# A change to a kernel

A Trainium2 kernel in raw Bass. Each change is traced through the code before it is run; then its result is given, and at the end why.

## The inputs

From the reference program:

~~~python
kernel_name = 'mk_conv_attn_hybrid_d2_conv_nchw256_r2_1ec99b'
~~~

The reference program's inputs, by name, type and shape:

~~~text
x: float32 [32, 128, 32, 32]
L0_conv_Wq: float32 [128, 128]
L0_conv_bq: float32 [128]
L0_conv_Wk: float32 [128, 128]
L0_conv_bk: float32 [128]
L0_conv_Wv: float32 [128, 128]
L0_conv_bv: float32 [128]
L1_attn_in_proj_w: float32 [2, 512, 128]
L1_attn_conv_w: float32 [2, 256, 4]
L1_attn_conv_b: float32 [2, 256]
L1_attn_x_proj_w: float32 [2, 48, 256]
L1_attn_dt_proj_w: float32 [2, 256, 16]
L1_attn_dt_proj_b: float32 [2, 256]
L1_attn_A_log: float32 [2, 256, 16]
L1_attn_Dp: float32 [2, 256]
L1_attn_out_proj_w: float32 [2, 128, 256]
L1_attn_ln_g: float32 [128]
L1_attn_ln_b: float32 [128]
L1_attn_w1: float32 [256, 128]
L1_attn_b1: float32 [256]
L1_attn_w2: float32 [128, 256]
L1_attn_b2: float32 [128]
L1_ffn_attention_mask: float32 [8, 1, 1, 2048]
L1_ffn_wr: float32 [128, 1]
L1_ffn_br: float32 [1]
L1_ffn_w1: float32 [128, 512]
L1_ffn_b1: float32 [512]
L1_ffn_w2: float32 [512, 128]
L1_ffn_b2: float32 [128]
~~~

## The kernel

This version passes the check below. Parts that the changes do not touch are left out, as marked.

~~~python
import concourse.bass as bass
from concourse import mybir
from contextlib import ExitStack
import numpy as np
def conv_attn_mamba_mod_kernel(nc, I, out):
    fp32 = mybir.dt.float32
    bf16 = mybir.dt.bfloat16
    ALU = mybir.AluOpType
    ACT = mybir.ActivationFunctionType
    AX = mybir.AxisListType
    B, C, T = I["x"].shape
    P = 128
    NB = T // P
    BANK = 512
    NCH = T // BANK
    QB = BANK // P
    DIRS, DI, KCONV = I["conv_w"].shape
    NH = DI // P
    DS = I["A_log"].shape[2]
    DR = I["dt_proj_w"].shape[2]
    HM = I["w1"].shape[1] // P
    HF = I["f_w1"].shape[1] // P
    PAD = KCONV - 1
# ... lines 24 to 28 left out
    QUARTERS = DIRS * NCH
    ALL = QUARTERS * DS
    QUAD = 32
    XROWS = 2 * QUAD
    CAR = 4
    HCOLS = BANK + CAR * DS
# ... lines 35 to 108 stand in the diff
    with ctx:
        def sb(name, shape, dtype=fp32):
            return ctx.enter_context(nc.sbuf_tensor(name, shape, dtype))
# ... lines 112 to 118 left out
        ones_row = sb("ones_row", [1, P])
        wq = sb("wq", [C, C])
        wk = sb("wk", [C, C])
# ... lines 122 to 125 left out
        w_z = sb("w_z", [C, DIRS, DI])
        w_conv = sb("w_conv", [C, DIRS, KCONV, DI])
        conv_b = sb("conv_b", [P, DIRS, NH])
        w_rows = sb("w_rows", [P, DIRS, NH, XROWS])
# ... lines 130 to 136 left out
        w1 = sb("w1", [C, HM * P])
        b1 = sb("b1", [P, HM])
        w2 = sb("w2", [P, HM, C])
        b2_rows = sb("b2_rows", [P, C])
        wr = sb("wr", [C, 1])
        wr_cols = sb("wr_cols", [C, P])
        br = sb("br", [P, 1])
        f_w1 = sb("f_w1", [C, HF * P])
        f_b1 = sb("f_b1", [P, HF])
        f_w2 = sb("f_w2", [P, HF, C])
        f_b2 = sb("f_b2", [1, C])
        minus_half = sb("minus_half", [P, NB])
        x_in = sb("x_in", [C, T])
        q = sb("q", [C, T])
        k_all = sb("k_all", [C, T])
# ... lines 152 to 154 left out
        probs_t = sb("probs_t", [P, NB, P])
# ... lines 156 to 166 left out
        xc = sb("xc", [P, QUARTERS, NH, BANK])
# ... lines 168 to 184 left out
        hid = sb("hid", [P, HF, T])
# ... lines 186 to 190 left out
        def by_block(tile):
            return tile.rearrange("p (b c) -> p b c", c=C)
        m_normed, n2 = by_block(tile_a[:, :]), by_block(tile_a[:, :])
        n2c, out_s = tile_b[:, :], tile_b[:, :]
        h1 = hid[:, HM, :]
# ... lines 196 to 199 left out
        ps = ctx.enter_context(nc.psum_tensor("ps", [P, 8, BANK], fp32))
        def banks(n):
            return ps[:, n:n + 2, :].rearrange("p b c -> p (b c)")
        def blocks(n):
            return by_block(banks(n))
        def cols(c):
            return slice(c * BANK, (c + 1) * BANK)
# ... lines 207 to 264 left out
        q_made, k_made, v_made = sem("q_made"), sem("k_made"), sem("v_made")
        q_kept, k_kept, v_kept = sem("q_kept"), sem("k_kept"), sem("v_kept")
        scores_made, max_made, probs_made = sem("scores_made"), sem("max_made"), sem("probs_made")
        probs_turned, probs_kept = sem("probs_turned"), sem("probs_kept")
        attn_made, rinv_made, t1_made = sem("attn_made"), sem("rinv_made"), sem("t1_made")
# ... lines 270 to 277 left out
        xc_made, xc_kept = sem("xc_made"), sem("xc_kept")
        rows_made, rows_kept, c_stored = sem("rows_made"), sem("rows_kept"), sem("c_stored")
# ... lines 280 to 283 left out
        z_made, z_kept = sem("z_made"), sem("z_kept")
        y_turned, y_skip, y_gated = sem("y_turned"), sem("y_skip"), sem("y_gated")
        m_made, m_kept = sem("m_made"), sem("m_kept")
# ... lines 287 to 289 left out
        g_made, y_made, y_kept = sem("g_made"), sem("y_made"), sem("y_kept")
        mt_made, b2_added = sem("mt_made"), sem("b2_added")
        hid1_made, hid1_kept, hid1_leaky = sem("hid1_made"), sem("hid1_kept"), sem("hid1_leaky")
        mlp_made, t2_made, base_made = sem("mlp_made"), sem("t2_made"), sem("base_made")
        w_made, w_row_kept, w_turned, w_col_kept = (sem(n) for n in ("w_made", "w_row_kept", "w_turned", "w_col_kept"))
        counted, summed, w_kept_made = sem("counted"), sem("summed"), sem("w_kept_made")
        hid2_made, hid2_kept, ffn_made, t3_made = (sem(n) for n in ("hid2_made", "hid2_kept", "ffn_made", "t3_made"))
        out_turned, out_kept = sem("out_turned"), sem("out_kept")
        def split(n):
            k, s = divmod(n, DS)
            return k % QUARTERS // NCH, k % NCH, k % 2, s
# ... lines 301 to 308 stand in the diff
            def att(i):
                return Y if i % 2 and not now else X
            def prep(k, per, amount):
                return per * prepared.index(k) + amount
            def closing(k, per, amount):
                return per * closed.index(k) + amount
            def gates(k, per, amount):
                return per * k + amount
            after = ALL + LEAD if nxt else ALL
            with nc.Block() as block:
                @block.sync
                def _(sp):
                    def load_c(n):
                        k, s = divmod(n, DS)
                        if s == 0 and n:
                            sp.wait_ge(c_stored, prep(k - 1, 16, 16))
                        if now and (n >= RING or last and n == RING - 1):
# ... lines 326 to 347 stand in the diff
                        if step < end_step and step + RING < (ALL + AHEAD if nxt else ALL):
                            load_c(step + RING)
                    if nxt and not now:
                        for n in range(AHEAD):
                            load_c(ALL + n)
                    if now:
                        sp.wait_ge(t1_moved, 16)
                    for n in range(RING if now else AHEAD if nxt else 0):
                        sp.wait_ge(c_loaded[n], 16 * (1 if not now else ALL // RING - (n < AHEAD and not nxt)))
# ... lines 357 to 359 left out
                def _(pe):
                    def mm(o, a, b, first=True, last=True):
                        return nc.tensor.matmul(o, a, b, start=first, stop=last)
# ... lines 363 to 366 left out
                    def turn_ub(n, half):
                        if half == 0 and now:
                            if n >= LEAD:
                                pe.wait_ge(ub_made, n - LEAD + 1)
                                pe.wait_ge(ub_made_pool, n - LEAD + 1)
                        elif half == 0:
                            pe.wait_ge(ub_made, n - ALL + 1)
                            pe.wait_ge(ub_made_pool, n - ALL + 1)
                        if now:
                            pe.wait_ge(h_made, NH * (n - 1) + half + 1)
# ... lines 377 to 408 stand in the diff
                        return t
                    def turn_y(k):
                        pe.wait_ge(y_kept, k + left)
                        if k:
                            pe.wait_ge(u_kept, prep(k - 1, 1, 1))
                        for half in range(NH):
# ... lines 415 to 437 stand in the diff
                        for part in due(AT_CONV[k], at):
                            half, tap = divmod(part, KCONV)
                            if part == 0 and k == QUARTERS - 1:
                                pe.wait_ge(ln_kept[0], 1)
                            if tap == 0 and k in closed:
                                pe.wait_ge(y_skip, closing(k, NH, half + 1))
                                if k == 0 and half == 1:
                                    pe.wait_ge(m_kept, closing(0, 1, 1))
                            t = mm(ps[:, Y + half, :], w_conv[:, r, tap, half * P:(half + 1) * P], tokens(r, tap, c),
# ... lines 447 to 460 stand in the diff
                                pe.wait_ge(m_kept, closing(k, 1, 1))
                            elif k < QUARTERS - 1:
                                pe.wait_ge(z_kept, gates(k, NH, NH))
                            for b in range(QB):
                                t = nc.tensor.transpose(ps[:, Y + 1, b * QUAD:(b + 1) * QUAD],
                                                        rows[0:QUAD, b * P:(b + 1) * P], ident[0:QUAD, 0:QUAD])
                            t.then_inc(b_made, 1)
                        if at == AT_DT[k]:
                            pe.wait_ge(rows_kept, prep(k, 1, 1))
# ... lines 470 to 474 left out
                        if at == AT_UT[k]:
                            pe.wait_ge(u_made, prep(k, 1, 1))
# ... lines 477 to 481 left out
                    def finish_last(at):
                        if at == LN_TURN[1]:
                            pe.wait_ge(ln_made[1], NB)
# ... lines 485 to 539 stand in the diff
                            turn_blocks(res, X).then_inc(out_turned, 1)
                    def attend_next(at):
                        if at == AT_XT:
                            pe.wait_ge(x_loaded, 16)
# ... lines 544 to 582 stand in the diff
                                pe.wait_ge(z_kept, gates(QUARTERS - 1, NH, NH))
                            if last:
                                pe.wait_ge(t2_made, 1)
                            turn_blocks(x_tok, X).then_inc(ln_turned[0], 1)
                    def aside(at):
                        for k in closed:
                            close(at, k)
# ... lines 590 to 614 stand in the diff
                                turn_ub(ALL, half)
                @block.scalar
                def _(act):
                    other_tables = [True]
                    def exp_tables():
                        if other_tables[0]:
                            nc.scalar.preload_act_table_set("natural_log_exp_and_others")
                        other_tables[0] = False
                    def decay(n, half):
                        r, c, slot, s = split(n)
                        if s == 0 and n >= DS:
                            act.wait_ge(dt_kept, prep(n // DS - 1, NH, half + 1))
                        if now:
                            act.wait_ge(h_made, NH * (n - 2) + half + 1)
                        exp_tables()
                        act.activation(da[:, n % 2, half, :], dt[:, slot, half, :], ACT.Exp,
                                       scale=a_neg[:, r, half, s:s + 1]).then_inc(da_made, 1)
                    def scale_u(n):
                        r, c, slot, s = split(n)
# ... lines 634 to 651 left out
                    def prepare(at, k):
                        r, slot, side = (k + 1) % QUARTERS // NCH, (k + 1) % QUARTERS, (k + 1) % 2
                        if at == AT_XC[k]:
# ... lines 655 to 659 left out
                            for half in range(NH):
                                act.wait_ge(xc_made, prep(k, NH, half + 1))
                                act.activation(xc[:, slot, half, :], ps[:, Y + half, :], ACT.Silu,
                                               bias=conv_b[:, r, half:half + 1]).then_inc(xc_kept, 1)
                        if at == AT_ROWKEEP[k]:
                            act.wait_ge(rows_made, prep(k, 1, 1))
                            if k and now:
                                act.wait_ge(dt_made, prep(k - 1, NH, NH))
                                act.wait_ge(c_stored, prep(k - 1, 16, 16))
                            act.activation(rows[:], ps[0:XROWS, Y, :], ACT.Copy).then_inc(rows_kept, 1)
                        if at == AT_DTEXP[k]:
# ... lines 671 to 676 stand in the diff
                        normalize(at, 1)
                        if at == LN_KEEP[1]:
                            act.wait_ge(ln_turned[1], 1)
                            act.activation(h1, banks(X), ACT.Identity, bias=ln_b[:], scale=ln_g[:]
                                           ).then_inc(ln_kept[1], 1)
                        for o in due(AT_HID1, at):
                            act.wait_ge(hid1_made, o + 1)
# ... lines 684 to 703 left out
                    def attend_next(at):
# ... lines 705 to 707 left out
                        if at == AT_KKEEP:
                            act.wait_ge(k_made, 1)
                            act.activation(k_all[:], banks(X), ACT.Identity, bias=bk[:]).then_inc(k_kept, 1)
                        if at == AT_VKEEP:
                            act.wait_ge(v_made, 1)
                            act.activation(v_tok[:], blocks(X), ACT.Copy).then_inc(v_kept, 1)
                        for i in due(at_exp, at):
                            exp_tables()
                            act.wait_ge(max_made, i + 1)
                            if i:
# ... lines 718 to 723 stand in the diff
                            act.activation(x_pad[:, PAD:PAD + T], banks(X), ACT.Copy).then_inc(ln_kept[0], 1)
                    def aside(at):
                        for k in prepared:
                            prepare(at, k)
                        if now:
                            for k in due(AT_ZKEEP, at):
                                if k == QUARTERS - 1 or last and k % NCH == 1:
# ... lines 731 to 739 stand in the diff
                            attend_next(at)
                        if last:
                            finish_last(at)
# ... lines 743 to 755 stand in the diff
                                scale_u(ALL + n)
                                for half in range(NH):
                                    decay(ALL + n, half)
                @block.gpsimd
                def _(pool):
                    def scale_u(n):
                        r, c, slot, s = split(n)
                        if s == 0 and n >= DS:
                            pool.wait_ge(u_kept, prep(n // DS - 1, 1, 1))
                            pool.wait_ge(b_kept, prep(n // DS - 1, 1, 1))
# ... lines 766 to 771 left out
                    def times_c(n):
                        r, c, slot, s = split(n)
# ... lines 774 to 783 left out
                    def inverse_deviation(n):
                        pool.wait_ge(ln_var[n], NB)
# ... lines 786 to 790 left out
                        pool.tensor_tensor(rstd[:, n, :], var_eps[:, n, :], minus_half[:], ALU.pow).then_inc(ln_eps[n], 1)
                        pool.wait_ge(ln_eps[n], 3)
                        pool.tensor_tensor(shift[:, n, :], shift[:, n, :], rstd[:, n, :], ALU.mult).then_inc(ln_rstd[n], 1)
# ... lines 794 to 838 stand in the diff
                @block.vector
                def _(dve):
                    def scan(n, half):
                        r, c, slot, s = split(n)
                        at = 0 if c else CAR * (DS - s)
                        if n >= LEAD:
                            dve.wait_ge(da_made, NH * (n - LEAD) + half + 1)
# ... lines 846 to 930 left out
                    def finish_last(at):
# ... lines 932 to 967 left out
                            dve.scalar_tensor_tensor(w_kept[:], heavier[:, 2, :], float(KEPT), w_col[:], ALU.is_lt, ALU.mult
                                                     ).then_inc(w_kept_made, 1)
                        for part in due(AT_T3, at):
# ... lines 971 to 977 stand in the diff
                    def attend_next(at):
                        if at == AT_XTOK:
                            dve.wait_ge(xt_made, 1)
                            dve.tensor_tensor(x_tok[:], blocks(X), bv_rows[:].unsqueeze(1).to_broadcast([P, NB, C]),
                                              ALU.add).then_inc(xt_kept, 1)
                        for i in due(at_max, at):
# ... lines 984 to 994 stand in the diff
                                dve.wait_ge(xt_kept, 1)
                                if now:
                                    dve.wait_ge(t1_moved, 16)
                            dve.wait_ge(rinv_made, i + 1)
                            dve.wait_ge(attn_made, i + 1)
# ... lines 1000 to 1002 left out
                    def aside(at):
                        for k in closed:
                            close(at, k)
                        for k in prepared:
                            prepare(at, k)
                        if nxt:
                            attend_next(at)
                        if last:
                            finish_last(at)
                    for n in range(end_step):
# ... lines 1013 to 1025 stand in the diff
        turn(-1, last=False, now=False, nxt=True)
        turn(0, last=False, now=True, nxt=True)
        with nc.Fori(1, B - 1) as image:
            turn(image, last=True, now=True, nxt=True)
        turn(B - 1, last=True, now=True, nxt=False)
        turn(B, last=True, now=False, nxt=False)
def kernel(**inputs):
# ... lines 1033 to 1036 left out
    P = 128
# ... lines 1038 to 1040 left out
    B, C, H, W = x.shape
    m = {k.removeprefix("L1_attn_"): v for k, v in a.items() if k.startswith("L1_attn_")}
    f = {k.removeprefix("L1_ffn_"): v for k, v in a.items() if k.startswith("L1_ffn_")}
    DIRS, DI, KCONV = m["conv_w"].shape
# ... lines 1045 to 1077 left out
~~~

## The check

Each version is built for the chip and then run in the instruction-level simulator with its race detector on. The run must end, and the outputs must be finite and agree with the reference within bounds. A version can fail by a data race, a semaphore race, a deadlock, NaN or inf, wrong values, a read of memory that it has not written, or a refusal by the build. The simulator fills memory that was never written with NaN and refuses most reads of bytes that still belong to an earlier tile.

## Change 1, to the kernel above

~~~diff
--- before.py
+++ after.py
@@ -35,74 +35,83 @@
     LEAD = 2
     RING = 4
     AHEAD = 2
+    SLOTS = 4
     DB, YA, Y, X = 0, 2, 4, 6
-    def each(h):
-        return tuple(2 * DS * k + h for k in range(QUARTERS))
-    AT_YT = (1, 34, 66, 98)
-    AT_SKIP = (5, 37, 66, 99)
-    STEP_GATE = ((3, 3), (18, 19), (33, 34), (50, 50))
+    AT_YT = (3, 68, 132, 196)
+    AT_SKIP = (11, 75, 132, 199)
+    AT_GATE = ((12, 12), (72, 76), (132, 136), (200, 200))
     AT_CONV = (
-        (5, 5, 7, 7, 9, 12, 12, 13), (37, 38, 39, 39, 41, 42, 44, 47), (66, 68, 68, 68, 70, 71, 72, 74), (102, 103, 103, 104, 106, 107, 107, 109))
-    AT_XC = (15, 46, 74, 110)
-    AT_Z = (15, 47, 76, 77)
-    AT_ZKEEP = (15, 47, 77, 78)
-    AT_ROWS = (16, 49, 79, 112)
-    AT_ROWKEEP = (18, 50, 83, 112)
-    AT_M = (8, 50, 81, 114)
-    AT_MKEEP = (10, 51, 83, 116)
-    AT_B = (18, 51, 87, 114)
-    AT_BKEEP = (20, 53, 87, 116)
-    AT_DT = (21, 52, 87, 116)
-    AT_DTCUT = (23, 55, 88, 118)
-    AT_DTEXP = (22, 54, 89, 119)
-    AT_DTMAX = (25, 56, 90, 120)
-    AT_U = (27, 58, 90, 121)
-    AT_UT = (26, 57, 90, 121)
-    AT_UKEEP = (28, 59, 92, 123)
-    STEP_CSTORE = (9, 28, 42, 54)
-    AT_XT, AT_XTOK = 1, 3
-    AT_Q, AT_QKEEP = 3, 6
-    AT_K, AT_KKEEP = 6, 7
-    AT_V, AT_VKEEP = 11, 11
-    AT_S = (12, 17, 24, 29, 35, 41, 47, 53)
-    AT_MAX = (14, 19, 25, 31, 37, 43, 49, 55)
-    AT_EXP = (14, 19, 27, 31, 37, 42, 48, 55)
-    AT_PT = (14, 20, 25, 31, 38, 44, 50, 55)
-    AT_PTKEEP = (17, 22, 27, 33, 39, 46, 51, 57)
-    AT_PV = (16, 21, 27, 33, 40, 45, 51, 59)
-    AT_T1 = (17, 23, 29, 35, 41, 47, 54, 61)
-    FIRST_S = tuple(12 + 5 * i for i in range(8))
-    FIRST_MAX = tuple(13 + 5 * i for i in range(8))
-    FIRST_EXP = tuple(13 + 5 * i for i in range(8))
-    FIRST_PT = tuple(17 + 5 * i for i in range(8))
-    FIRST_PTKEEP = tuple(18 + 5 * i for i in range(8))
-    FIRST_PV = tuple(18 + 5 * i for i in range(8))
-    FIRST_T1 = tuple(19 + 5 * i for i in range(8))
-    LN_STATS = {0: (38, 62), 1: (2, 12), 2: (78, 81)}
-    LN_AGGR = {0: (40, 62), 1: (2, 14), 2: (80, 81)}
-    STEP_LN = {0: 32, 1: 11, 2: 41}
-    LN_APPLY = {0: (67, 69), 1: (27, 27), 2: (85, 85)}
-    LN_TURN = {0: 85, 1: 61, 2: 88}
-    LN_KEEP = {0: 86, 1: 65, 2: 89}
-    STEP_MT = (7, 7)
-    STEP_B2 = (8, 9)
-    STEP_T1OLD = 5
-    AT_W1 = (66, 70)
-    AT_HID1 = (67, 73)
-    AT_LEAKY = (72, 75)
-    AT_W2 = (75, 76)
-    AT_T2 = 77
-    STEP_BASE = (43, 45)
-    AT_W, AT_WKEEP = 90, 90
-    AT_WTURN, AT_WCOL = 98, 99
-    AT_RANK = (100, 104, 104, 106, 108, 112, 112, 116)
-    AT_WK = 116
-    AT_HID = (99, 102, 103, 106)
-    AT_GELU = (98, 103, 105, 109)
-    AT_FFN = (109, 111, 115, 115)
-    AT_T3 = (117, 117)
-    AT_OUT, AT_OUTKEEP = 118, 123
-    STEP_STORE = 61
+        (11, 11, 15, 15, 19, 24, 24, 27), (75, 76, 79, 79, 83, 84, 88, 95), (132, 136, 136, 136, 140, 143, 144, 148), (204, 207, 207, 208, 212, 215, 215, 219))
+    AT_XC = (31, 92, 148, 220)
+    AT_Z = ((31, 31), (95, 95), (152, 152), (155, 155))
+    AT_ZKEEP = (31, 95, 155, 156)
+    AT_ROWS = ((32, 32), (99, 99), (159, 159), (224, 224))
+    AT_ROWKEEP = (36, 100, 167, 224)
+    AT_M = ((16, 16), (100, 100), (163, 163), (228, 228))
+    AT_MKEEP = (20, 103, 167, 232)
+    AT_B = (36, 103, 175, 228)
+    AT_BKEEP = (40, 107, 175, 232)
+    AT_DT = (43, 104, 175, 232)
+    AT_DTCUT = (47, 111, 176, 236)
+    AT_DTEXP = (44, 108, 179, 239)
+    AT_DTLN = (44, 108, 179, 239)
+    AT_DTMAX = (51, 112, 180, 240)
+    AT_U = (55, 116, 180, 243)
+    AT_UT = (52, 115, 180, 243)
+    AT_UKEEP = (56, 119, 184, 247)
+    AT_CSTORE = (36, 112, 168, 216)
+    AT_XT = 3
+    AT_XTOK = 7
+    AT_Q = (7, 7)
+    AT_QKEEP = 12
+    AT_K = (12, 12)
+    AT_KKEEP = 15
+    AT_V = (23, 23)
+    AT_VKEEP = 23
+    AT_S = (24, 24, 35, 35, 48, 48, 59, 59, 71, 71, 83, 83, 95, 95, 107, 107)
+    AT_MAX = (28, 39, 51, 63, 75, 87, 99, 111)
+    AT_EXP = (28, 39, 55, 63, 75, 84, 96, 111)
+    AT_PT = (28, 40, 51, 63, 76, 88, 100, 111)
+    AT_PTKEEP = (35, 44, 55, 67, 79, 91, 103, 115)
+    AT_RINV = (35, 44, 55, 67, 79, 92, 103, 115)
+    AT_PV = (32, 32, 43, 43, 55, 55, 67, 67, 80, 80, 91, 91, 103, 103, 119, 119)
+    AT_T1 = (35, 47, 59, 71, 83, 95, 108, 123)
+    LN_STATS = {0: (76, 124), 1: (4, 24), 2: (156, 163)}
+    LN_AGGR = {0: (80, 124), 1: (4, 28), 2: (160, 163)}
+    LN_POW = {0: 128, 1: 44, 2: 164}
+    LN_APPLY = {0: (135, 139), 1: (55, 55), 2: (171, 171)}
+    LN_TURN = {0: 171, 1: 123, 2: 176}
+    LN_KEEP = {0: 172, 1: 131, 2: 179}
+    AT_MT = (28, 28)
+    AT_B2 = (32, 36)
+    AT_T1OLD = 20
+    AT_W1 = (132, 132, 140, 140)
+    AT_HID1 = (135, 147)
+    AT_LEAKY = (144, 151)
+    AT_W2 = (151, 151, 152, 152)
+    AT_T2 = 155
+    AT_BASE = (172, 180)
+    AT_W = (180, 180)
+    AT_WKEEP = 180
+    AT_WTURN = 196
+    AT_WCOL = 199
+    AT_RANK = (200, 208, 208, 212, 216, 224, 224, 232)
+    AT_WK = 232
+    AT_HID = (199, 199, 204, 204, 207, 207, 212, 212)
+    AT_GELU = (196, 207, 211, 219)
+    AT_FFN = (219, 219, 223, 223, 231, 231, 231, 231)
+    AT_T3 = (235, 235)
+    AT_OUT = 236
+    AT_OUTKEEP = 247
+    AT_STORE = 244
+    FIRST = SLOTS * 12
+    FIRST_S = tuple(FIRST + 4 * i for i in range(8) for c in range(2))
+    FIRST_MAX = tuple(FIRST + 1 + 4 * i for i in range(8))
+    FIRST_EXP = tuple(FIRST + 1 + 4 * i for i in range(8))
+    FIRST_PT = tuple(FIRST + 4 + 4 * i for i in range(8))
+    FIRST_PTKEEP = tuple(FIRST + 5 + 4 * i for i in range(8))
+    FIRST_PV = tuple(FIRST + 5 + 4 * i for i in range(8) for c in range(2))
+    FIRST_T1 = tuple(FIRST + 6 + 4 * i for i in range(8))
     def due(slots, g):
         return [part for part, at in enumerate(slots) if at == g]
     ctx = ExitStack()
@@ -301,8 +310,8 @@
         def turn(image, last, now, nxt):
             prepared = [k for k in range(QUARTERS) if (now if k < QUARTERS - 1 else nxt)]
             at_s, at_max, at_exp = (AT_S, AT_MAX, AT_EXP) if now else (FIRST_S, FIRST_MAX, FIRST_EXP)
-            at_pt, at_ptkeep, at_pv, at_t1 = ((AT_PT, AT_PTKEEP, AT_PV, AT_T1) if now else
-                                              (FIRST_PT, FIRST_PTKEEP, FIRST_PV, FIRST_T1))
+            at_pt, at_ptkeep, at_rinv, at_pv, at_t1 = ((AT_PT, AT_PTKEEP, AT_RINV, AT_PV, AT_T1) if now else
+                                                       (FIRST_PT, FIRST_PTKEEP, FIRST_PTKEEP, FIRST_PV, FIRST_T1))
             closed = [k for k in range(QUARTERS) if (now if k else last)]
             end_step = ALL if now else 0
             left = 1 if last else 0
@@ -326,22 +335,23 @@
                             sp.wait_ge(g_made, n - RING + 1 + left)
                         sp.dma_start(c_all[:, n % RING, :], c_rows[k % QUARTERS, s:s + 1, :].to_broadcast([P, BANK])
                                      ).then_inc(c_loaded[n % RING], 16)
-                    def aside(step):
-                        for k in due(STEP_CSTORE, step):
+                    def aside(at):
+                        for k in due(AT_CSTORE, at):
                             if k in prepared:
                                 sp.wait_ge(rows_kept, prep(k, 1, 1))
                                 sp.dma_start(c_rows[(k + 1) % QUARTERS], rows[QUAD + DR:XROWS, :]).then_inc(c_stored, 16)
-                        if step == STEP_T1OLD and now:
+                        if at == AT_T1OLD and now:
                             if last:
                                 sp.wait_ge(mt_made, 2)
                             sp.dma_start(t1_old[:], t1[:]).then_inc(t1_moved, 16)
-                        if step == STEP_STORE and last:
+                        if at == AT_STORE and last:
                             sp.wait_ge(out_kept, 1)
                             sp.dma_start(out[image - 1], out_s).then_inc(stored, 16)
                     if nxt:
                         sp.dma_start(x_in[:], I["x"][image + 1]).then_inc(x_loaded, 16)
                     for step in range(ALL):
-                        aside(step)
+                        for part in range(SLOTS):
+                            aside(SLOTS * step + part)
                         if step == 0 and now:
                             for n in range(AHEAD, RING):
                                 load_c(n)
@@ -377,32 +387,32 @@
                         for b in range(QB):
                             t = flip(ps[:, DB + half, b * P:(b + 1) * P], ub[:, n % 2, b, half * P:(half + 1) * P])
                         t.then_inc(dbx_made, 1)
-                    def add_y(n):
+                    def add_y(n, part):
                         k, s = divmod(n, DS)
-                        pe.wait_ge(g_made, n + 1 + left)
-                        if s == 0 and k + left:
-                            pe.wait_ge(y_kept, k + left)
-                        for b in range(QB):
+                        if part == 0:
+                            pe.wait_ge(g_made, n + 1 + left)
+                            if s == 0 and k + left:
+                                pe.wait_ge(y_kept, k + left)
+                        for b in (2 * part, 2 * part + 1):
                             for half in range(NH):
                                 t = add_flip(banks(YA)[:, b * DI + half * P:b * DI + (half + 1) * P],
                                              g[:, n % 2, half, b * P:(b + 1) * P],
                                              s == 0 and b % 2 == 0 and half == 0,
                                              s == DS - 1 and b % 2 == 1 and half == NH - 1)
-                        t.then_inc(y_made, 1)
+                        if part:
+                            t.then_inc(y_made, 1)
                     def tokens(r, tap, c):
                         if r == 0:
                             return x_pad[:, tap + c * BANK:tap + (c + 1) * BANK]
                         at = T + 2 * PAD - 1 - tap - c * BANK
                         return x_pad[:, at:at - BANK:-1]
-                    def gate(k):
+                    def gate(k, half):
                         r, c = divmod(k, NCH)
-                        for half in range(NH):
-                            if k < QUARTERS - 1:
-                                pe.wait_ge(xc_kept, prep(k, NH, half + 1))
-                            else:
-                                pe.wait_ge(z_kept, gates(k - 1, NH, half + 1))
-                            t = mm(ps[:, Y + half, :], w_z[:, r, half * P:(half + 1) * P], tokens(r, PAD, c))
-                        t.then_inc(z_made, 1)
+                        if k < QUARTERS - 1:
+                            pe.wait_ge(xc_kept, prep(k, NH, half + 1))
+                        else:
+                            pe.wait_ge(z_kept, gates(k - 1, NH, half + 1))
+                        mm(ps[:, Y + half, :], w_z[:, r, half * P:(half + 1) * P], tokens(r, PAD, c)).then_inc(z_made, 1)
                     def turn_blocks(src, bank):
                         for i in range(NB):
                             t = flip(banks(bank)[:, i * P:(i + 1) * P], src[:, i, :])
@@ -415,23 +425,25 @@
                             for b in range(QB):
                                 t = flip(ps[:, Y + half, b * P:(b + 1) * P], y_tok[:, b, half * P:(half + 1) * P])
                         t.then_inc(y_turned, 1)
-                    def project(k):
+                    def project(k, part):
                         r, slot = (k - 1) % QUARTERS // NCH, (k - 1) % QUARTERS
-                        pe.wait_ge(y_gated, closing(k, NH, NH))
-                        if k == QUARTERS - 1 and k in prepared:
-                            pe.wait_ge(xc_kept, prep(k, NH, NH))
-                        elif k and k in prepared:
-                            pe.wait_ge(z_kept, gates(k if k < QUARTERS - 2 else k + 1, NH, NH))
-                        for b in range(QB):
+                        if part == 0:
+                            pe.wait_ge(y_gated, closing(k, NH, NH))
+                            if k == QUARTERS - 1 and k in prepared:
+                                pe.wait_ge(xc_kept, prep(k, NH, NH))
+                            elif k and k in prepared:
+                                pe.wait_ge(z_kept, gates(k if k < QUARTERS - 2 else k + 1, NH, NH))
+                        for b in (2 * part, 2 * part + 1):
                             for half in range(NH):
                                 t = mm(ps[:, Y + 1, b * C:(b + 1) * C], xc[:, slot, half, b * P:(b + 1) * P],
                                        w_out[:, r, half, :], half == 0, half == NH - 1)
-                        t.then_inc(m_made, 1)
+                        if part:
+                            t.then_inc(m_made, 1)
                     def close(at, k):
                         if at == AT_YT[k]:
                             turn_y(k)
-                        if at == AT_M[k]:
-                            project(k)
+                        for part in due(AT_M[k], at):
+                            project(k, part)
                     def prepare(at, k):
                         r, c = divmod((k + 1) % QUARTERS, NCH)
                         slot = (k + 1) % QUARTERS
@@ -447,14 +459,14 @@
                                    tap == 0, tap == KCONV - 1)
                             if tap == KCONV - 1:
                                 t.then_inc(xc_made, 1)
-                        if at == AT_ROWS[k]:
-                            pe.wait_ge(xc_kept, prep(k, NH, NH))
-                            if k < QUARTERS - 1:
-                                pe.wait_ge(z_kept, gates(k if k < QUARTERS - 2 else k + 1, NH, 1))
-                            for half in range(NH):
-                                t = mm(ps[0:XROWS, Y, :], w_rows[:, r, half, :], xc[:, slot, half, :],
-                                       half == 0, half == NH - 1)
-                            t.then_inc(rows_made, 1)
+                        for half in due(AT_ROWS[k], at):
+                            if half == 0:
+                                pe.wait_ge(xc_kept, prep(k, NH, NH))
+                                if k < QUARTERS - 1:
+                                    pe.wait_ge(z_kept, gates(k if k < QUARTERS - 2 else k + 1, NH, 1))
+                            t = mm(ps[0:XROWS, Y, :], w_rows[:, r, half, :], xc[:, slot, half, :], half == 0, half == NH - 1)
+                            if half == NH - 1:
+                                t.then_inc(rows_made, 1)
                         if at == AT_B[k]:
                             pe.wait_ge(rows_kept, prep(k, 1, 1))
                             if k and k in closed:
@@ -485,55 +497,57 @@
                             if nxt:
                                 pe.wait_ge(t1_made, NB)
                             turn_blocks(m_normed, X).then_inc(ln_turned[1], 1)
-                        for o in due(AT_W1, at):
-                            if o == 0:
+                        for part in due(AT_W1, at):
+                            o, c = divmod(part, NCH)
+                            if part == 0:
                                 pe.wait_ge(ln_kept[1], 1)
-                            else:
+                            elif c == 0:
                                 pe.wait_ge(hid1_kept, o)
-                            for c in range(NCH):
-                                t = mm(ps[:, X + c, :], w1[:, o * P:(o + 1) * P], h1[:, cols(c)])
-                            t.then_inc(hid1_made, 1)
+                            t = mm(ps[:, X + c, :], w1[:, o * P:(o + 1) * P], h1[:, cols(c)])
+                            if c == NCH - 1:
+                                t.then_inc(hid1_made, 1)
                         for part in due(AT_W2, at):
-                            pe.wait_ge(hid1_leaky, HM)
-                            for b in range(QB):
-                                i = QB * part + b
+                            if part == 0:
+                                pe.wait_ge(hid1_leaky, HM)
+                            for i in (2 * part, 2 * part + 1):
                                 for o in range(HM):
-                                    t = mm(ps[:, X + part, b * C:(b + 1) * C], hid[:, o, i * P:(i + 1) * P], w2[:, o, :],
+                                    t = mm(banks(X)[:, i * C:(i + 1) * C], hid[:, o, i * P:(i + 1) * P], w2[:, o, :],
                                            o == 0, o == HM - 1)
-                            t.then_inc(mlp_made, 1)
+                            if part % 2:
+                                t.then_inc(mlp_made, 1)
                         if at == LN_TURN[2]:
                             pe.wait_ge(ln_made[2], NB)
                             pe.wait_ge(ln_kept[0] if nxt else t2_made, 1)
                             turn_blocks(n2, X).then_inc(ln_turned[2], 1)
-                        if at == AT_W:
+                        for c in due(AT_W, at):
                             pe.wait_ge(ln_kept[2], 1)
-                            for c in range(NCH):
-                                t = mm(ps[:, X + c, :], wr_cols[:], n2c[:, cols(c)])
-                            t.then_inc(w_made, 1)
+                            t = mm(ps[:, X + c, :], wr_cols[:], n2c[:, cols(c)])
+                            if c == NCH - 1:
+                                t.then_inc(w_made, 1)
                         if at == AT_WTURN:
                             pe.wait_ge(w_row_kept, 1)
                             for i in range(NB):
                                 t = nc.tensor.transpose(ps[:, X, i:i + 1], w_row[0:1, i * P:(i + 1) * P],
                                                         ident[0:1, 0:1])
                             t.then_inc(w_turned, 1)
-                        for o in due(AT_HID, at):
-                            if o == 0:
+                        for part in due(AT_HID, at):
+                            o, c = divmod(part, NCH)
+                            if part == 0:
                                 pe.wait_ge(w_col_kept, 1)
-                            else:
+                            elif c == 0:
                                 pe.wait_ge(hid2_kept, o)
-                            for c in range(NCH):
-                                t = mm(ps[:, X + c, :], f_w1[:, o * P:(o + 1) * P], n2c[:, cols(c)])
-                            t.then_inc(hid2_made, 1)
-                        for pair in due(AT_FFN, at):
-                            if pair == 0:
+                            t = mm(ps[:, X + c, :], f_w1[:, o * P:(o + 1) * P], n2c[:, cols(c)])
+                            if c == NCH - 1:
+                                t.then_inc(hid2_made, 1)
+                        for i in due(AT_FFN, at):
+                            if i == 0:
                                 pe.wait_ge(hid2_kept, HF)
-                            if pair % 2 == 0:
-                                mm(by_block(ps[:, X + pair // 2, :]), ones_row[:],
+                            if i % QB == 0:
+                                mm(by_block(ps[:, X + i // QB, :]), ones_row[:],
                                    f_b2[:].unsqueeze(1).to_broadcast([1, QB, C]), True, False)
-                            for i in (2 * pair, 2 * pair + 1):
-                                for o in range(HF):
-                                    t = mm(banks(X)[:, i * C:(i + 1) * C], hid[:, o, i * P:(i + 1) * P], f_w2[:, o, :],
-                                           False, i % QB == QB - 1 and o == HF - 1)
+                            for o in range(HF):
+                                t = mm(banks(X)[:, i * C:(i + 1) * C], hid[:, o, i * P:(i + 1) * P], f_w2[:, o, :],
+                                       False, i % QB == QB - 1 and o == HF - 1)
                             t.then_inc(ffn_made, 1)
                         if at == AT_OUT:
                             pe.wait_ge(t3_made, NB)
@@ -544,39 +558,44 @@
                             for i in range(NB):
                                 t = flip(banks(X)[:, i * C:(i + 1) * C], x_in[:, i * P:(i + 1) * P])
                             t.then_inc(xt_made, 1)
-                        if at == AT_Q:
+                        for c in due(AT_Q, at):
                             pe.wait_ge(xt_kept, 1)
-                            for c in range(NCH):
-                                t = mm(ps[:, X + c, :], wq[:], x_in[:, cols(c)])
-                            t.then_inc(q_made, 1)
-                        if at == AT_K:
+                            t = mm(ps[:, X + c, :], wq[:], x_in[:, cols(c)])
+                            if c == NCH - 1:
+                                t.then_inc(q_made, 1)
+                        for c in due(AT_K, at):
                             pe.wait_ge(q_kept, 1)
-                            for c in range(NCH):
-                                t = mm(ps[:, X + c, :], wk[:], x_in[:, cols(c)])
-                            t.then_inc(k_made, 1)
-                        if at == AT_V:
+                            t = mm(ps[:, X + c, :], wk[:], x_in[:, cols(c)])
+                            if c == NCH - 1:
+                                t.then_inc(k_made, 1)
+                        for c in due(AT_V, at):
                             pe.wait_ge(k_kept, 1)
-                            for i in range(NB):
+                            for i in range(QB * c, QB * (c + 1)):
                                 t = mm(banks(X)[:, i * C:(i + 1) * C], x_in[:, i * P:(i + 1) * P], wv[:])
-                            t.then_inc(v_made, 1)
-                        for i in due(at_s, at):
-                            if i == 0:
+                            if c == NCH - 1:
+                                t.then_inc(v_made, 1)
+                        for part in due(at_s, at):
+                            i, c = divmod(part, NCH)
+                            if part == 0:
                                 pe.wait_ge(v_kept, 1)
-                            elif now or i > 1:
+                            elif c == 0 and (now or i > 1):
                                 pe.wait_ge(t1_made, i if now else i - 1)
-                            for c in range(NCH):
-                                t = mm(ps[:, att(i) + c, :], q[:, i * P:(i + 1) * P], k_all[:, cols(c)])
-                            t.then_inc(scores_made, 1)
+                            t = mm(ps[:, att(i) + c, :], q[:, i * P:(i + 1) * P], k_all[:, cols(c)])
+                            if c == NCH - 1:
+                                t.then_inc(scores_made, 1)
                         for i in due(at_pt, at):
                             pe.wait_ge(probs_made, i + 1)
                             for b in range(NB):
                                 t = flip(banks(att(i))[:, b * P:(b + 1) * P], probs[:, b * P:(b + 1) * P])
                             t.then_inc(probs_turned, 1)
-                        for i in due(at_pv, at):
-                            pe.wait_ge(probs_kept, i + 1)
-                            for b in range(NB):
+                        for part in due(at_pv, at):
+                            i, c = divmod(part, NCH)
+                            if c == 0:
+                                pe.wait_ge(probs_kept, i + 1)
+                            for b in range(QB * c, QB * (c + 1)):
                                 t = mm(ps[:, att(i), 0:C], probs_t[:, b, :], v_tok[:, b, :], b == 0, b == NB - 1)
-                            t.then_inc(attn_made, 1)
+                            if c == NCH - 1:
+                                t.then_inc(attn_made, 1)
                         if at == LN_TURN[0]:
                             pe.wait_ge(ln_made[0], NB)
                             if now:
@@ -590,25 +609,31 @@
                         for k in prepared:
                             prepare(at, k)
                         if now:
-                            for k in due(AT_Z, at):
-                                gate(k)
+                            for k in range(QUARTERS):
+                                for half in due(AT_Z[k], at):
+                                    gate(k, half)
                         if nxt:
                             attend_next(at)
                         if last:
                             finish_last(at)
                     if last and not now:
-                        add_y(-1)
+                        for part in range(2):
+                            add_y(-1, part)
                     for n in range(end_step):
                         if n + 1 < ALL or nxt:
                             turn_ub(n + 1, 0)
-                        aside(2 * n)
+                        aside(SLOTS * n)
                         if n + 1 < ALL or nxt:
                             turn_ub(n + 1, 1)
+                        aside(SLOTS * n + 1)
                         if n or last:
-                            add_y(n - 1)
-                        aside(2 * n + 1)
+                            add_y(n - 1, 0)
+                        aside(SLOTS * n + 2)
+                        if n or last:
+                            add_y(n - 1, 1)
+                        aside(SLOTS * n + 3)
                     if not now:
-                        for at in range(2 * ALL):
+                        for at in range(SLOTS * ALL):
                             aside(at)
                         if nxt:
                             for half in range(NH):
@@ -671,6 +696,8 @@
                             exp_tables()
                             act.wait_ge(dt_cut, prep(k, NH, NH))
                             act.activation(dt[:, side, :, :], dt[:, side, :, :], ACT.Exp).then_inc(dt_exp, 1)
+                        if at == AT_DTLN[k]:
+                            exp_tables()
                             act.wait_ge(dt_exp, prep(k, 1, 1))
                             act.activation(dt[:, side, :, :], dt[:, side, :, :], ACT.Ln, bias=1.0).then_inc(dt_log, 1)
                     def finish_last(at):
@@ -718,6 +745,11 @@
                                 act.wait_ge(probs_turned, i)
                             act.activation(probs[:], banks(att(i)), ACT.Exp, bias=nmax[:, i:i + 1],
                                            accum_out=rowsum[:, i:i + 1]).then_inc(probs_made, 1)
+                        for i in due(at_ptkeep, at):
+                            act.wait_ge(probs_turned, i + 1)
+                            if i:
+                                act.wait_ge(attn_made, i)
+                            act.activation(probs_t[:], blocks(att(i)), ACT.Copy).then_inc(probs_kept, 1)
                         normalize(at, 0)
                         if at == LN_KEEP[0]:
                             act.wait_ge(ln_turned[0], 1)
@@ -731,9 +763,9 @@
                                     act.wait_ge(y_gated, closing((k - 1) % QUARTERS, NH, NH))
                                 if k == QUARTERS - 2:
                                     act.wait_ge(y_gated, closing(k - 1, NH, NH))
-                                act.wait_ge(z_made, gates(k, 1, 1))
                                 other_tables[0] = True
                                 for half in range(NH):
+                                    act.wait_ge(z_made, gates(k, NH, half + 1))
                                     act.activation(sz[:, k % NCH, half, :], ps[:, Y + half, :], ACT.Silu
                                                    ).then_inc(z_kept, 1)
                         if nxt:
@@ -743,13 +775,16 @@
                     for n in range(end_step):
                         if n + LEAD < after:
                             scale_u(n + LEAD)
-                        aside(2 * n)
-                        aside(2 * n + 1)
+                        aside(SLOTS * n)
+                        aside(SLOTS * n + 1)
                         if n + LEAD < after:
-                            for half in range(NH):
-                                decay(n + LEAD, half)
+                            decay(n + LEAD, 0)
+                        aside(SLOTS * n + 2)
+                        if n + LEAD < after:
+                            decay(n + LEAD, 1)
+                        aside(SLOTS * n + 3)
                     if not now:
-                        for at in range(2 * ALL):
+                        for at in range(SLOTS * ALL):
                             aside(at)
                         if nxt:
                             for n in range(LEAD):
@@ -794,45 +829,48 @@
                     def half_sum(o, a, b, part):
                         some = slice(QB * part, QB * (part + 1))
                         return pool.tensor_tensor(o[:, some, :], a[:, some, :], b[:, some, :], ALU.add)
-                    def aside(step):
+                    def aside(at):
                         for k in closed:
                             slot = (k - 1) % QUARTERS
-                            for half in due(STEP_GATE[k], step):
+                            for half in due(AT_GATE[k], at):
                                 pool.wait_ge(y_skip, closing(k, NH, half + 1))
                                 if k:
                                     pool.wait_ge(z_kept, gates(k - 1, NH, half + 1))
                                 pool.tensor_tensor(xc[:, slot, half, :], xc[:, slot, half, :], sz[:, slot % NCH, half, :],
                                                    ALU.mult).then_inc(y_gated, 1)
                         if last:
-                            for part in due(STEP_MT, step):
+                            for part in due(AT_MT, at):
                                 if part == 0:
                                     pool.wait_ge(m_kept, closing(0, 1, 1))
                                 half_sum(res, m_sum, t1_old, part).then_inc(mt_made, 1)
-                            for part in due(STEP_B2, step):
+                            for part in due(AT_B2, at):
                                 pool.wait_ge(mt_made, part + 1)
                                 some = slice(QB * part, QB * (part + 1))
                                 pool.tensor_tensor(res[:, some, :], res[:, some, :],
                                                    b2_rows[:].unsqueeze(1).to_broadcast([P, QB, C]), ALU.add
                                                    ).then_inc(b2_added, 1)
                             for n in (1, 2):
-                                if step == STEP_LN[n]:
+                                if at == LN_POW[n]:
                                     inverse_deviation(n)
-                            for part in due(STEP_BASE, step):
+                            for part in due(AT_BASE, at):
                                 pool.wait_ge(ln_made[2], NB)
                                 half_sum(res, res, n2, part).then_inc(base_made, 1)
-                        if nxt and step == STEP_LN[0]:
+                        if nxt and at == LN_POW[0]:
                             inverse_deviation(0)
                     if last:
                         times_c(-1)
                     for n in range(end_step):
                         if n + LEAD < after:
                             scale_u(n + LEAD)
-                        aside(n)
+                        aside(SLOTS * n)
+                        aside(SLOTS * n + 1)
                         if n < ALL - 1:
                             times_c(n)
+                        aside(SLOTS * n + 2)
+                        aside(SLOTS * n + 3)
                     if not now:
-                        for step in range(ALL):
-                            aside(step)
+                        for at in range(SLOTS * ALL):
+                            aside(at)
                         if nxt:
                             for n in range(LEAD):
                                 scale_u(ALL + n)
@@ -971,7 +1009,7 @@
                             if part == 0:
                                 dve.wait_ge(w_kept_made, 1)
                             dve.wait_ge(base_made, part + 1)
-                            dve.wait_ge(ffn_made, 2 * (part + 1))
+                            dve.wait_ge(ffn_made, QB * (part + 1))
                             for i in range(QB * part, QB * (part + 1)):
                                 dve.scalar_tensor_tensor(res[:, i, :], blocks(X)[:, i, :], w_kept[:, i:i + 1],
                                                          res[:, i, :], ALU.mult, ALU.add).then_inc(t3_made, 1)
@@ -984,11 +1022,8 @@
                             dve.wait_ge(scores_made, i + 1)
                             dve.tensor_reduce(nmax[:, i:i + 1], banks(att(i)), AX.X, ALU.max, negate=True
                                               ).then_inc(max_made, 1)
-                        for i in due(at_ptkeep, at):
-                            dve.wait_ge(probs_turned, i + 1)
-                            if i:
-                                dve.wait_ge(attn_made, i)
-                            dve.tensor_copy(probs_t[:], blocks(att(i))).then_inc(probs_kept, 1)
+                        for i in due(at_rinv, at):
+                            dve.wait_ge(probs_made, i + 1)
                             dve.reciprocal(rinv[:, i:i + 1], rowsum[:, i:i + 1]).then_inc(rinv_made, 1)
                         for i in due(at_t1, at):
                             if i == 0:
@@ -1013,13 +1048,15 @@
                         scan(n, 0)
                         if n % DS == 1 and (n > DS or last):
                             keep_y(n // DS - 1)
-                        aside(2 * n)
+                        aside(SLOTS * n)
+                        aside(SLOTS * n + 1)
                         scan(n, 1)
-                        aside(2 * n + 1)
+                        aside(SLOTS * n + 2)
+                        aside(SLOTS * n + 3)
                     if last and not now:
                         keep_y(-1)
                     if not now:
-                        for at in range(2 * ALL):
+                        for at in range(SLOTS * ALL):
                             aside(at)
             nums = [s.num for s in turn_sems]
             nc.all_engine_barrier(sems_to_clear=range(min(nums), max(nums) + 1))
~~~

### Trace

**Step 1. Hunks in order.**
- Constants: `SLOTS = 4`. Old half-step tables (two places per step) and step tables become quarter-step tables. New names: `AT_RINV`, `AT_DTLN`, `LN_POW`, `FIRST`.
- `turn`: `at_rinv` is added.
- SP: `aside` runs four times per step (c_rows, t1_old, stores).
- PE: `add_y`, `gate`, `project`, rows, w1, w2, w, hid, ffn, q, k, v, scores and pv are split into parts. Banks are YA, Y and X. `z_made` counts per half, `ffn_made` per block.
- ACT: `dt` Ln gets its own slot, the `probs_t` copy arrives here, `z_made` is waited per half, and decays interleave with asides.
- Pool: step tables become slots, with asides around `times_c`.
- DVE: `ffn_made` wait becomes `QB * (part + 1)`, the `probs_t` copy leaves, the reciprocal waits on `probs_made`, and asides are regrouped.

**Step 2. Does the renumbering move work across the scan handshake?** `turn_ub(n + 1, 1)` waits for `h_made` 2n+2, that is scan(n,1). DVE now runs slots 4n and 4n+1 before scan(n,1), while PE runs 4n+1 after `turn_ub(n + 1, 1)`. A DVE item at 4n+1 needing a PE item at 4n+1 would hang. In the now-tables every value is 0 or 3 modulo 4: `AT_CONV` 11, 24, 143, 208; `AT_T1` 35, 108, 123; `AT_RANK` 200..232. Slots 1 and 2 are empty there. Old even 2m maps to 4m and old odd 2m+1 to 4m+3, as in 37 to 75, 66 to 132, 123 to 247. The exception is `AT_PTKEEP[5]`, old 46, now 91. The `FIRST_` tables use slots 1 and 2, but with `end_step` 0 no scans run there. PE, DVE and Pool therefore keep their old order around scans.

**Step 3. ACT order.** Old: both asides, then both decays. New: A(4n), decay 0, decay 1, A(4n+3). So A(4n+3) now waits on scan(n,1), through `act.wait_ge(h_made, NH * (n - 2) + half + 1)` with n+2. Could scan(n,1) need ACT's A(4n+3)? Consumers placed before their producer are the ones to try.
- PE PT[2] at 51 (n=12) waits `probs_made` 3 from ACT slot 55 (n=13), behind decay(15,1), so behind scan(13,1). That scan needs `turn_ub(13, 1)`, which PE issued in n=12 before slot 51. No cycle.
- PE PT[7] and EXP[7] at 111 (n=27): decay(29,1) needs scan(27,1), whose `turn_ub(27, 1)` was issued in n=26.
- ACT GELU[0] at 196 waits PE slot 199. PE needs scan(49,1), whose decay(49) ran at ACT n=47. ACT slot 196 still precedes decay(51), as before.

For quarter starts, decay(16), (32), (48) and (64) at n=14, 30, 46, 62 wait `dt_kept`. `AT_DTMAX` 51, 112, 180, 240 lies before slots 56, 120, 184, 248. The lines that increment `dt_kept` are left out; the placement leaves room.

**Step 4. The `probs_t` copy on ACT.** `act.wait_ge(probs_turned, i + 1)` covers the PE transposes; `act.wait_ge(attn_made, i)` covers the previous PV's reads of `probs_t`. PE waits `probs_kept, i + 1`, with ACT as sole visible producer. ScalarE may read PSUM, and the destination is the SBUF tensor `probs_t`. Could PE write bank X while ACT reads it? PV waits `probs_kept`, and the next scores wait `t1_made`, which follows `attn_made`. Both are ordered after the copy, so the Trainium skill's PSUM collision between two engines in one bank does not arise.

**Step 5. Does that copy hang?**
- i=0: PE PV at 32 (n=8) waits ACT slot 35, behind decay(10,1) and scan(8,1). `turn_ub(8, 1)` was issued in PE n=7, and no printed DVE table puts an item at 32 that needs PE's PV. It clears.
- i=1: PE PV at 43 waits ACT slot 44. There `prepare` comes first: DTEXP[0] at 44 waits `dt_cut` from DVE slot 47. DVE slot 47 also holds T1[1], which needs `attn_made` 2, which needs this very PV. Is it a ring? DVE's `aside` runs `prepare(at, k)` before `attend_next(at)`, so the cut precedes T1[1]. PE's slot 43 likewise issues DT in `prepare` before PV. DVE slot 44 has RINV[1], needing only `probs_made` 2 from slot 39. scan(11,1) needs `turn_ub(11, 1)`, issued in n=10 ahead of slot 43. The chain is DT, cut, exp, Ln, copy, PV, T1: no ring.
- i=2: ACT slot 55 runs exp(2) before copy(2); PT[2] at PE 51 sits between them and needs only exp(2).
- i=5: copy at ACT 91, PV at PE 91, PT at 88. i=7: 115, 119, 111. Both run forward.

**Step 6. First-turn tables.** Scores(i) is at 48+4i, max and exp at 49+4i, PT at 52+4i, copy, rinv and PV at 53+4i, T1 at 54+4i. At ACT 53+4i, exp(i+1) precedes copy(i) and needs max(i+1). On DVE, `due(at_max, at)` precedes rinv(i). Max(i+1) needs scores(i+1) at PE 52+4i, which waits `t1_made` i, that is T1(i-1) at 50+4i, following PV(i-1) at 49+4i. exp(i+1) waits `probs_turned` i+1 from PT(i), ahead of PV(i) on PE. Last trip: exp 77, PT 80, copy 81, T1 82, before `LN_STATS` 124; the first four T1 end at 66, before 76.

**Step 7. Reciprocal.** `dve.wait_ge(probs_made, i + 1)` follows the exp that writes `rowsum[:, i:i + 1]` through `accum_out`. T1 then waits `rinv_made, i + 1`; RINV[5] at 92 precedes T1[5] at 95. Next-image reuse lies beyond `nc.all_engine_barrier`.

**Step 8. Split counts.** `z_made` rises by 2 per gate; `gates(k, NH, half + 1)` is 1, 2 for k=0 and 7, 8 for k=3. PE may write Y+1 while ACT reads Y: different banks, and each half waits its own `xc_kept` or `z_kept`. `ffn_made` reaches 4 and 8 against waits of 4 and 8. `mlp_made` rises at parts 1 and 3, giving 2 as before. `y_made`, `m_made`, `attn_made` still rise once, on the last part. Other readers of `z_made` in left-out lines cannot be seen.

**Step 9. Accumulation across parts.** The skill says a start clears the whole bank's bits. `add_y` starts at b=0 in YA and b=2 in YA+1, one start per bank at s=0, as before. FFN starts once per bank, at i=0 and i=4, with `ones_row`; the other blocks accumulate with `False`. PV starts at b=0 and stops at b=7 with both parts in one slot. w2 writes `banks(X)[:, i * C:(i + 1) * C]`, two groups completed in turn per part; a later start keeps finished data.

**Step 10. SP and Pool.** 9 becomes 36, 5 becomes 20, 61 becomes 244, all at part 0 of the same step. Pool's 18, 19 become 72, 76, still before `times_c`. `half_sum` is unchanged. No buffer grows.

**Step 11. Weighing.** No printed line gives a fault. The riskiest new access is ACT's `probs_t` copy behind DTEXP at slot 44, closed by DVE's `prepare` preceding `attend_next`; the write itself is closed by `act.wait_ge(attn_made, i)`. Left-out DVE and ACT lines leave a modest hang risk. The forecast is a pass.

Verdict before the run: it passes the check (chance of passing: 88 in 100).

### Result

The version passed the check.

## Why change 1 passed

A near version deadlocked:

~~~text
DeadlockException: Deadlock detected!
simulate(): machine quiescent with 45 timeline(s) still parked — deadlock:
  core 0 I-1438: parked on SemWait { wait: SyncWait { sync_type: semaphore, id: 117, ant_name: Some("probs_kept"), wait_mode: sem_ge_imm, wait_value: Some(6), wait_reg: None }, receive_overhead_ns: 29 }
  core 0 I-2742: parked on SemWait { wait: SyncWait { sync_type: semaphore, id: 143, ant_name: Some("xc_made"), wait_mode: sem_ge_imm, wait_value: Some(4), wait_reg: None }, receive_overhead_ns: 8 }
[cut]
~~~

From that version to this one:

~~~diff
--- before.py
+++ after.py
@@ -38,70 +38,70 @@
     SLOTS = 4
     DB, YA, Y, X = 0, 2, 4, 6
-    AT_YT = (2, 68, 132, 196)
-    AT_SKIP = (10, 74, 132, 198)
+    AT_YT = (3, 68, 132, 196)
+    AT_SKIP = (11, 75, 132, 199)
     AT_GATE = ((12, 12), (72, 76), (132, 136), (200, 200))
     AT_CONV = (
-        (10, 10, 14, 14, 18, 24, 24, 26), (74, 76, 78, 78, 82, 84, 88, 94), (132, 136, 136, 136, 140, 142, 144, 148), (204, 206, 206, 208, 212, 214, 214, 218))
-    AT_XC = (30, 92, 148, 220)
-    AT_Z = ((30, 30), (94, 94), (152, 152), (154, 154))
-    AT_ZKEEP = (30, 94, 154, 156)
-    AT_ROWS = ((32, 32), (98, 98), (158, 158), (224, 224))
-    AT_ROWKEEP = (36, 100, 166, 224)
-    AT_M = ((16, 16), (100, 100), (162, 162), (228, 228))
-    AT_MKEEP = (20, 102, 166, 232)
-    AT_B = (36, 102, 174, 228)
-    AT_BKEEP = (40, 106, 174, 232)
-    AT_DT = (42, 104, 174, 232)
-    AT_DTCUT = (46, 110, 176, 236)
-    AT_DTEXP = (44, 108, 178, 238)
-    AT_DTLN = (44, 108, 178, 238)
-    AT_DTMAX = (50, 112, 180, 240)
-    AT_U = (54, 116, 180, 242)
-    AT_UT = (52, 114, 180, 242)
-    AT_UKEEP = (56, 118, 184, 246)
+        (11, 11, 15, 15, 19, 24, 24, 27), (75, 76, 79, 79, 83, 84, 88, 95), (132, 136, 136, 136, 140, 143, 144, 148), (204, 207, 207, 208, 212, 215, 215, 219))
+    AT_XC = (31, 92, 148, 220)
+    AT_Z = ((31, 31), (95, 95), (152, 152), (155, 155))
+    AT_ZKEEP = (31, 95, 155, 156)
+    AT_ROWS = ((32, 32), (99, 99), (159, 159), (224, 224))
+    AT_ROWKEEP = (36, 100, 167, 224)
+    AT_M = ((16, 16), (100, 100), (163, 163), (228, 228))
+    AT_MKEEP = (20, 103, 167, 232)
+    AT_B = (36, 103, 175, 228)
+    AT_BKEEP = (40, 107, 175, 232)
+    AT_DT = (43, 104, 175, 232)
+    AT_DTCUT = (47, 111, 176, 236)
+    AT_DTEXP = (44, 108, 179, 239)
+    AT_DTLN = (44, 108, 179, 239)
+    AT_DTMAX = (51, 112, 180, 240)
+    AT_U = (55, 116, 180, 243)
+    AT_UT = (52, 115, 180, 243)
+    AT_UKEEP = (56, 119, 184, 247)
     AT_CSTORE = (36, 112, 168, 216)
-    AT_XT = 2
-    AT_XTOK = 6
-    AT_Q = (6, 6)
+    AT_XT = 3
+    AT_XTOK = 7
+    AT_Q = (7, 7)
     AT_QKEEP = 12
     AT_K = (12, 12)
-    AT_KKEEP = 14
-    AT_V = (22, 22)
-    AT_VKEEP = 22
-    AT_S = (24, 24, 34, 34, 48, 48, 58, 58, 70, 70, 82, 82, 94, 94, 106, 106)
-    AT_MAX = (28, 38, 50, 62, 74, 86, 98, 110)
-    AT_EXP = (28, 38, 54, 62, 74, 84, 96, 110)
-    AT_PT = (28, 40, 50, 62, 76, 88, 100, 110)
-    AT_PTKEEP = (34, 44, 54, 66, 78, 92, 102, 114)
-    AT_RINV = (34, 44, 54, 66, 78, 92, 102, 114)
-    AT_PV = (32, 32, 42, 42, 54, 54, 66, 66, 80, 80, 90, 90, 102, 102, 118, 118)
-    AT_T1 = (34, 46, 58, 70, 82, 94, 108, 122)
-    LN_STATS = {0: (76, 124), 1: (4, 24), 2: (156, 162)}
-    LN_AGGR = {0: (80, 124), 1: (4, 28), 2: (160, 162)}
+    AT_KKEEP = 15
+    AT_V = (23, 23)
+    AT_VKEEP = 23
+    AT_S = (24, 24, 35, 35, 48, 48, 59, 59, 71, 71, 83, 83, 95, 95, 107, 107)
+    AT_MAX = (28, 39, 51, 63, 75, 87, 99, 111)
+    AT_EXP = (28, 39, 55, 63, 75, 84, 96, 111)
+    AT_PT = (28, 40, 51, 63, 76, 88, 100, 111)
+    AT_PTKEEP = (35, 44, 55, 67, 79, 91, 103, 115)
+    AT_RINV = (35, 44, 55, 67, 79, 92, 103, 115)
+    AT_PV = (32, 32, 43, 43, 55, 55, 67, 67, 80, 80, 91, 91, 103, 103, 119, 119)
+    AT_T1 = (35, 47, 59, 71, 83, 95, 108, 123)
+    LN_STATS = {0: (76, 124), 1: (4, 24), 2: (156, 163)}
+    LN_AGGR = {0: (80, 124), 1: (4, 28), 2: (160, 163)}
     LN_POW = {0: 128, 1: 44, 2: 164}
-    LN_APPLY = {0: (134, 138), 1: (54, 54), 2: (170, 170)}
-    LN_TURN = {0: 170, 1: 122, 2: 176}
-    LN_KEEP = {0: 172, 1: 130, 2: 178}
+    LN_APPLY = {0: (135, 139), 1: (55, 55), 2: (171, 171)}
+    LN_TURN = {0: 171, 1: 123, 2: 176}
+    LN_KEEP = {0: 172, 1: 131, 2: 179}
     AT_MT = (28, 28)
     AT_B2 = (32, 36)
     AT_T1OLD = 20
     AT_W1 = (132, 132, 140, 140)
-    AT_HID1 = (134, 146)
-    AT_LEAKY = (144, 150)
-    AT_W2 = (150, 150, 152, 152)
-    AT_T2 = 154
+    AT_HID1 = (135, 147)
+    AT_LEAKY = (144, 151)
+    AT_W2 = (151, 151, 152, 152)
+    AT_T2 = 155
     AT_BASE = (172, 180)
     AT_W = (180, 180)
     AT_WKEEP = 180
     AT_WTURN = 196
-    AT_WCOL = 198
+    AT_WCOL = 199
     AT_RANK = (200, 208, 208, 212, 216, 224, 224, 232)
     AT_WK = 232
-    AT_HID = (198, 198, 204, 204, 206, 206, 212, 212)
-    AT_GELU = (196, 206, 210, 218)
-    AT_FFN = (218, 218, 222, 222, 230, 230, 230, 230)
-    AT_T3 = (234, 234)
+    AT_HID = (199, 199, 204, 204, 207, 207, 212, 212)
+    AT_GELU = (196, 207, 211, 219)
+    AT_FFN = (219, 219, 223, 223, 231, 231, 231, 231)
+    AT_T3 = (235, 235)
     AT_OUT = 236
-    AT_OUTKEEP = 246
+    AT_OUTKEEP = 247
     AT_STORE = 244
     FIRST = SLOTS * 12
~~~

The risk is the `probs_t` copy, which left Vector for Scalar's in-order queue. There `aside` runs `prepare` before `attend_next`, so a copy can queue behind a wait that only later Tensor work can meet.

In the near version, `AT_PTKEEP` puts copy 5 at 92, the slot of `AT_XC[1]`. Scalar first waits `xc_made` for `prep(1, NH, 2)`, which is 4. The last tap of `AT_CONV[1]` raises it at Tensor slot 94. Tensor is held earlier, at slot 90, by PV 5 on `pe.wait_ge(probs_kept, i + 1)`, which is 6. The two printed waits, `probs_kept` 6 and `xc_made` 4, are this ring; the message names no engine.

This version's `AT_PTKEEP = (35, 44, 55, 67, 79, 91, 103, 115)` puts copy 5 at 91, ahead of XC at 92. The copy needs `probs_turned` 6 (PT at 88) and `attn_made` 5 (PV 4 at 80). It also sits behind decay(24,1), which needs scan(22,1) and so `turn_ub(22, 1)`, issued in n=21. PV 5 then goes on and Tensor reaches the tap at 95. The rule, in-order queues, comes from the code and the Trainium skill's page "PSUM — Partial Sum Buffer", which calls ScalarE's queue strict FIFO and has matmuls start and complete in program order. Before the change the copy ran on Vector, so XC on Scalar could not block it.

On a chip. No chip run of this version is shown, and a pass in the simulator leaves that open.

The trace in hindsight. Step 4 rightly orders the copy's data, and step 5 found the right kind of ring at slot 44, closed by `prepare` preceding `attend_next` on Vector. The ring that really threatens is at 91 and 92. Step 2 noticed that `AT_PTKEEP[5]` is the exception, 91 instead of 92, but did not ask why. Step 5 passed i=5 with "Both run forward" without testing XC[1] at 92 against the conv tap at 95, and step 11 named slot 44 as the riskiest place. So the outcome was reached without the deciding slot. The run settles the hang doubts that steps 3, 8 and 11 left on unprinted lines, for the simulator.

To carry over. When a copy moves to another in-order engine queue under a slot table, list the waits that run before it there, same-slot ones included, and check that none needs work its own consumer queue issues after waiting for the copy.
